# Thresholded depthwise-separable convolution with layer norms and capacity-limited mixture of experts

A Trainium2 kernel in raw Bass, and a series of changes to it. Each change is traced through the code, then its result is given.

The kernel is written with one instruction stream per engine, and semaphores carry every order between them. A first part walks through 16 images in steps of two per pair: at one step, different images, told apart by the lag given to `image`, are being normalised, convolved, masked and turned into rows, with buffers alternating by `q`. PE sums four taps of the depthwise convolution in `psC`, and DVE adds the other five in `conv`; ACT applies activations and sign counts that decide which channels are kept. A search on DVE, ACT and PE then selects tokens for eight experts of 1024 slots each, and PE, ACT and DVE run the experts over gathered rows in two halves. Finally the expert sums are transposed back and added to the kept residual.

## The inputs

The reference program's inputs, by name, type and shape:

~~~text
x: float32 [16, 128, 28, 28]
L0_conv_dw_w: float32 [128, 1, 3, 3]
L0_conv_dw_b: float32 [128]
L0_conv_bn1_g: float32 [128]
L0_conv_bn1_b: float32 [128]
L0_conv_bn1_m: float32 [128]
L0_conv_bn1_v: float32 [128]
L0_conv_pw_w: float32 [128, 128, 1, 1]
L0_conv_pw_b: float32 [128]
L0_conv_bn2_g: float32 [128]
L0_conv_bn2_b: float32 [128]
L0_conv_bn2_m: float32 [128]
L0_conv_bn2_v: float32 [128]
L0_ffn_Wr: float32 [128, 8]
L0_ffn_W1: float32 [8, 128, 512]
L0_ffn_b1: float32 [8, 512]
L0_ffn_W2: float32 [8, 512, 128]
L0_ffn_b2: float32 [8, 128]
~~~

## The kernel

This version passes the check below. Parts that the changes do not touch are left out, as marked.

~~~python
from contextlib import ExitStack
import concourse.bass as bass
from concourse import mybir
ALU = mybir.AluOpType
ACT = mybir.ActivationFunctionType
AX_X = mybir.AxisListType.X
F32 = mybir.dt.float32
F16 = mybir.dt.float16
I32 = mybir.dt.int32
U32 = mybir.dt.uint32
ds = bass.ds
B, C, H, W = 16, 128, 28, 28
HW = H * W
P = 112
TPI = HW // P
TILES = B * TPI
N = B * HW
E, F, CAP = 8, 512, 1024
SB = CAP // 128
FT = F // 128
ROW = C + E
HALF = HW // 2
LINES = H // 2
PW = W + 2
HS = CAP // 2
DW_THRESH, PW_THRESH = 4.0, 0.001
BN_EPS, LN_C_EPS, LN_T_EPS = 1e-5, 1e-6, 1e-5
BANK_TILES = (range(4), range(4, TPI))
PE_TAPS = 4
TAPS = [(dy, dx) for dy in range(3) for dx in range(3)]
DVE_TAPS = len(TAPS) - PE_TAPS
LOOP_FIRST, LOOP_END, LAST_PAIR = 3, B // 2 - 1, B // 2 + 3
ROUNDS = 16
OFFSET = HW / 2
LIMIT = float(CAP - B * OFFSET)
UNROLL = 5
BUFS = 4
ENDS = 4
SECOND = E // 2
# ... lines 40 to 49 left out
def image(pair, u, lag):
    o = u - lag
    img, use = pair * 2 + o, pair + o // 2
    active = not isinstance(pair, int) or 0 <= img < B
    return active, img, o % 2, use
def since(number, first):
    return not isinstance(number, int) or number >= first
def build(nc, x, dw_w, dw_b, bn1_g, bn1_b, bn1_m, bn1_v, pw_w, pw_b, bn2_g, bn2_b, bn2_m, bn2_v,
          Wr, W1, b1, W2, b2, out):
# ... lines 59 to 62 left out
    with ExitStack() as ctx:
        def sb(name, shape, dt=F32):
            return ctx.enter_context(nc.sbuf_tensor(name, shape, dt))
        def sem(name):
            return ctx.enter_context(nc.semaphore(name))
        def pair_of(name):
            return [sem(f"{name}{q}") for q in range(2)]
        rows_dram = nc.dram_tensor("token_rows", (N, ROW), F32).ap()
        y_dram = nc.dram_tensor("moe_sum", (N, C), F32).ap()
        late_dram = nc.dram_tensor("moe_sum_late", (N, C), F32).ap()
# ... lines 73 to 75 left out
        psA, psB, psC, psD = (ctx.enter_context(nc.psum_tensor(f"ps{n}", [128, 2, 512], F32)) for n in "ABCD")
# ... lines 77 to 175 left out
        def ln_region(img):
            return row_tiles if isinstance(img, int) and img in (1, 3) else ln_tiles
        last_tiles = psC[0:P, :, :].rearrange("p a (t c) -> p (a t) c", c=C)
        def row_region(img):
            if isinstance(img, int) and img == B - 1:
                return last_tiles
            return ln_tiles if isinstance(img, int) and img == B - 3 else row_tiles
        hidden_bank = [psB[:, 0, :], psB[:, 1, :], psC[:, 0, :], psC[:, 1, :]]
        def logit_region(img):
            return row_region(img)[:, TPI, 0:TPI * E].rearrange("p (t e) -> p t e", e=E)
# ... lines 186 to 224 left out
        PM = 10
        @block.sync
        def _(sp):
            def load_x(img, q):
                sp.dma_start(x_in[:, q:q + 1, :], x_d[:, ds(img, 1), :]).then_inc(s_xin[q], 16)
# ... lines 230 to 234 left out
            def step(pair, u):
# ... lines 236 to 240 left out
                if on:
                    if since(img, 2):
                        sp.wait_ge(s_x1, img - 1)
                    sp.dma_start(x_res[:, q:q + 1, :], x_d[:, ds(img, 1), :]).then_inc(s_xres[q], 16)
                    if isinstance(img, int) and img == 0:
                        sp.wait_ge(s_const, 1)
                    sp.dma_start(y_t[:, ds(img, 1), :, :].rearrange("p i t c -> p (i t) c"),
# ... lines 248 to 259 left out
            def load_w(e, q):
                sp.dma_start(w1[:, q:q + 1, :], w1_d[:, ds(e, 1), :]).then_inc(s_w1[q], 16)
                sp.dma_start(w2[:, q, :].rearrange("p (t d) -> p t d", d=C),
                             w2_d[:, ds(e, 1), :, :].rearrange("p e t d -> p (e t) d")).then_inc(s_w2[q], 16)
# ... lines 264 to 283 left out
            def load_y(img, k):
                sp.dma_start(y_in[k].rearrange("p (t c) -> p t c", c=C),
                             late_t[:, ds(img, 1), :, :].rearrange("p i t c -> p (i t) c")).then_inc(s_yl[k], 16)
# ... lines 287 to 378 left out
        def _(act):
# ... lines 380 to 384 left out
            def ln_root(img):
                nc.scalar.activation(ln_sm[:, 4, :], ln_sm[:, 3, :], ACT.Sqrt, bias=eps_c[0:P, :],
                                     scale=1.0 / C).then_inc(s_std1, 1)
# ... lines 388 to 391 left out
            def step(pair, u):
                onN, imgN, _, _ = image(pair, u, -1)
                on2, img2, q2, _ = image(pair, u, 2)
                on3, img3, q3, _ = image(pair, u, 3)
                on5, img5, q5, use5 = image(pair, u, 5)
                on, img, q, use = image(pair, u, 0)
                def norm_rows():
                    act.wait_ge(s_sc, img5 + 6)
                    if since(img5, 2):
                        act.wait_ge(s_rows[q5], use5 * 16)
                    for t in range(TPI):
                        ins = nc.scalar.activation(rows[:, q5, t * ROW:t * ROW + C], row_region(img5)[:, t, :], ACT.Identity,
                                                   bias=row_sm[:, 6, t:t + 1], scale=row_sm[:, 5, t:t + 1])
                    ins.then_inc(s_n3, 1)
                def second_activation():
# ... lines 407 to 412 left out
                    if since(img3, 1):
                        act.wait_ge(s_kp2, img3)
                    if on2 and since(img2, 1):
                        act.wait_ge(s_sg1, img2)
                    act.wait_ge(s_h2, img3 * 2 + 2)
                    nc.scalar.activation(signs[:, :], act2[:, q3, :], ACT.Sign, bias=limits[:, 1:2],
                                         accum_out=keep2[:, 0:1]).then_inc(s_sg2, 1)
                def first_signs():
                    if since(img2, 1):
                        act.wait_ge(s_kp1, img2)
                    if on3:
                        act.wait_ge(s_sg2, img3 + 1)
                    act.wait_ge(s_h1, img2 + 1)
                    nc.scalar.activation(signs[:, :], act1[:, q2, :], ACT.Sign, bias=limits[:, 0:1],
                                         accum_out=keep1[:, 0:1]).then_inc(s_sg1, 1)
                def first_activation():
                    if isinstance(img2, int) and img2 == 0:
                        act.wait_ge(s_setup, 1)
                    act.wait_ge(s_tap, img2 + 1)
                    if since(img2, 2):
                        act.wait_ge(s_pw, img2 * 2 - 2)
                    nc.scalar.activation(act1[:, q2, :], conv[:, q2, :], ACT.Relu,
                                         bias=fold[:, 8:9], scale=fold[:, 4:5]).then_inc(s_h1, 1)
                ending = not image(pair, u, 1)[0]
                if ending and on3:
                    second_activation()
                if ending and on2:
                    first_activation()
                    first_signs()
                if on5:
                    norm_rows()
                if on3 and not on and not ending:
                    second_activation()
                if on:
# ... lines 447 to 449 left out
                    for tiles in BANK_TILES:
# ... lines 451 to 453 left out
                        ins.then_inc(s_n1, 1)
                    if isinstance(img, int) and img == 0:
                        act.wait_ge(s_wps, 1)
                        nc.scalar.activation(pw_T[:, :], psB[:, 0, 0:128], ACT.Copy)
                        nc.scalar.activation(b1_T[:, :], psB[:, 0, 128:128 + E * FT], ACT.Copy).then_inc(s_wsb, 1)
                if on3 and on:
                    second_activation()
                if on2 and not ending:
                    first_activation()
                on4, img4, _, _ = image(pair, u, 4)
                def roots():
                    if onN:
                        act.wait_ge(s_mom, imgN + 1)
                        ln_root(imgN)
                    if on4:
                        act.wait_ge(s_mom, img4 + 6)
                        nc.scalar.activation(row_sm[:, 4, :], row_sm[:, 3, :], ACT.Sqrt, bias=eps_t[0:P, :],
                                             scale=1.0 / C).then_inc(s_std3, 1)
                if on4 and not on:
                    roots()
                if on:
                    if isinstance(img, int) and img == 0:
                        act.wait_ge(s_const, 1)
                    if since(img, 2):
# ... lines 478 to 483 left out
                if on:
                    roots()
                if on2 and not ending:
                    first_signs()
            steps(act, step)
            def count_signs(r, last=False):
                act.wait_ge(s_cand, r + 1)
                for column, lo in ((3, 0),) if last else ((3, 0), (2, HALF)):
                    value = 0 if last else column
                    ins = nc.scalar.activation(signs[:, lo:HW] if column == 3 else signs2[:, :], odd_dist[:, lo:HW].bitcast(F32),
                                               ACT.Sign, bias=cand[:, value:value + 1].bitcast(F32), scale=-1.0,
                                               accum_out=sign_sum[:, column:column + 1])
                ins.then_inc(s_sgn, 1)
            def take_logits(a):
                act.wait_ge(s_ltt, a + 1)
                nc.scalar.activation(logits_T[:, a * 4 * P:(a + 1) * 4 * P], psD[0:P, a, 0:4 * P],
                                     ACT.Copy).then_inc(s_ltc, 1)
# ... lines 501 to 513 left out
            def take_turned(e, h):
                act.wait_ge(s_pt, e * 2 + h + 1)
                nc.scalar.activation(picked_T[:, h * HS:(h + 1) * HS], psA[:, h, :], ACT.Copy).then_inc(s_ptc, 1)
            def gate_exps(e):
                for h in range(2):
                    act.wait_ge(s_gat[h][e % BUFS], e // BUFS * (8 * SB) + 8 * SB)
                if since(e, 1):
                    act.wait_ge(s_gt, e)
                act.sem_inc(s_act, 1)
                nc.scalar.activation(gate_e[:, :], picked_in[e % BUFS][:, :, C + e:C + e + 1].rearrange("s b a -> s (b a)"),
                                     ACT.Exp, bias=neg_max[:, ds(e, 1)]).then_inc(s_ge, 1)
            def load_gelu():
                nc.scalar.activation(warm[:, :], eps_c[:, :], ACT.Gelu)
            def gelus(e, h, some=range(FT)):
                for f in some:
                    act.wait_ge(s_l1, e * (2 * FT) + (h * FT + f + 1))
                    act.sem_inc(s_act, 1)
                    nc.scalar.activation(hid[:, f, h * HS:(h + 1) * HS], hidden_bank[f], ACT.Gelu,
                                         bias=b1_T[:, ds(e * FT + f, 1)]).then_inc(s_gelu, 1)
# ... lines 533 to 566 left out
        def _(pe):
            pe.wait_ge(s_ident, 1)
            def turn_weights():
                pe.wait_ge(s_avg, 1)
                pe.wait_ge(s_w, 48)
                nc.tensor.transpose(psB[:, 0, 0:128], pw_raw[:, :], ident[:, :])
                nc.tensor.transpose(psB[:, 0, 128:128 + E * FT], b1_raw[:, :], ident[0:E * FT, 0:E * FT])
                nc.tensor.matmul(psB[:, 0, 384:384 + E], avg[:, :], wr_raw[:, :], start=True, stop=True).then_inc(s_wps, 1)
# ... lines 575 to 584 left out
            def turn_x(img, q, use):
                pe.wait_ge(s_xin[q], use * 16 + 16)
                for a, tiles in enumerate(BANK_TILES):
                    if isinstance(img, int) and img in (2, 3):
                        pe.wait_ge(s_n1, img * 2 + a - 3)
                    elif since(img, 4):
# ... lines 591 to 596 left out
            def step(pair, u):
                onN, imgN, qN, useN = image(pair, u, -1)
                filling = isinstance(imgN, int) and imgN < 4
                if filling:
                    turn_x(imgN, qN, useN)
                on1, img1, q1, use1 = image(pair, u, 1)
                on3, img3, q, use = image(pair, u, 3)
                if on1:
                    if isinstance(img1, int) and img1 == 0:
                        pe.wait_ge(s_setup, 1)
                    pe.wait_ge(s_pad, img1 * 2 + 1)
                    conv_half(img1, q1, 0)
                if on3:
                    pe.wait_ge(s_wm, img3 + 1)
                    if on1:
                        pe.wait_ge(s_pad, img1 * 2 + 2)
                    else:
                        pe.wait_ge(s_h2, img3 * 2)
# ... lines 615 to 618 left out
                if on:
                    if isinstance(img, int) and img == B - 3:
                        pe.wait_ge(s_n1, B * 2)
                    elif isinstance(img, int) and img == B - 1:
                        pe.wait_ge(s_taken, B * 2)
                    elif isinstance(img, int) and img == 0:
                        pe.wait_ge(s_n1, 8)
                    elif since(img, 1):
                        before_it = img - 1 if isinstance(img, int) and img > B - 3 else img
                        pe.wait_ge(s_n3, before_it)
                        pe.wait_ge(s_rl, before_it)
# ... lines 630 to 637 left out
                    ins.then_inc(s_t3, 1)
                if onN and not filling:
                    turn_x(imgN, qN, useN)
                if on1:
                    pe.wait_ge(s_pad, img1 * 2 + 2)
                    conv_half(img1, q1, 1)
                on, img, q, use = image(pair, u, 0)
                if on:
                    if on3:
                        pe.wait_ge(s_h2, img3 * 2 + 2)
                    elif since(img, 1):
# ... lines 649 to 675 left out
            def totals(r):
                pe.wait_ge(s_sgn, r + 1)
                nc.tensor.matmul(psA[:, 0, 0:4], half_same[:, :], sign_sum[:, :], start=True, stop=False)
                pe.wait_ge(s_cnt, r + 1)
                nc.tensor.matmul(psA[:, 0, 0:4], same16[:, :], cnt[:, :], start=False, stop=True).then_inc(s_tot, 1)
# ... lines 681 to 686 left out
            def spread(n, column):
                return nc.tensor.transpose(psB[:, 0, n * 128:(n + 1) * 128], column.to_broadcast([128, 128]), ident[:, :])
# ... lines 689 to 694 left out
            def ties(e):
                pe.wait_ge(s_pm, e * PM + 4)
                nc.tensor.matmul(psD[0:P, 0, 120:122], before[:, :], s_run[:, :, P - 1], start=True, stop=True).then_inc(s_tie1, 1)
            def slot_ranks(e):
                for b in range(SB):
                    if b % 4 == 0:
                        pe.wait_ge(s_own, e * 2 + (b // 4 + 1))
                    ins = nc.tensor.matmul(psD[:, b // 4, (b % 4) * 128:(b % 4) * 128 + P + 1], s_in[:, b * 128:(b + 1) * 128],
                                           s_abs[:, :], start=True, stop=True)
                    if b % 4 == 3:
                        ins.then_inc(s_g, 1)
            def turn_picked(e, h):
                if e == 1:
                    pe.wait_ge(s_yb, 1)
                pe.wait_ge(s_gat[h][e % BUFS], e // BUFS * (8 * SB) + 8 * SB)
                for b in range(4):
                    ins = nc.tensor.transpose(psA[:, h, b * 128:(b + 1) * 128], picked_in[e % BUFS][:, h * 4 + b, 0:C], ident[:, :])
                ins.then_inc(s_pt, 1)
            pe.wait_ge(s_ltc, 2)
            for e in range(2):
                if e:
                    pe.wait_ge(s_idx, e * 2)
                ties(e)
                slot_ranks(e)
            def hidden(e, q, h, after, some=range(FT)):
                pe.wait_ge(s_ptc, e * 2 + h + 1)
                for f in some:
                    if h == 1:
                        pe.wait_ge(s_gelu, e * (2 * FT) + f + 1)
                    elif since(e, 1):
                        if f < 2:
                            pe.wait_ge(s_gelu, e * (2 * FT) + f - 3)
                        else:
                            pe.wait_ge(s_yb, e * 2 + f - 3)
                    nc.tensor.matmul(hidden_bank[f], w1[:, q, f * 128:(f + 1) * 128], picked_T[:, h * HS:(h + 1) * HS],
                                     start=True, stop=True).then_inc(s_l1, 1)
                    if f in after:
                        after[f](2 if e == 0 else e + 3)
            def down(e, q, h):
                first = isinstance(e, int) and e == 0 and h == 0
                pe.wait_ge(s_gelu, FT if first else e * (2 * FT) + (FT + 3 + h))
                for b in range(4):
                    lo = h * HS + b * 128
                    for f in range(FT):
                        ins = nc.tensor.matmul((psA if first else psC)[:, h, b * C:(b + 1) * C], hid[:, f, lo:lo + 128],
                                               w2[:, q, f * C:(f + 1) * C], start=(f == 0), stop=(f == FT - 1))
                ins.then_inc(s_l2, 1)
            def first_ties(e):
                pe.wait_ge(s_idx, e * 2)
                ties(e)
            def first_expert():
                pe.wait_ge(s_idx, 4)
                ties(2)
                turn_picked(0, 0)
                pe.wait_ge(s_w1[0], 16)
                hidden(0, 0, 0, {2: slot_ranks})
                turn_picked(0, 1)
                hidden(0, 0, 1, {}, range(2))
                first_ties(3)
                pe.wait_ge(s_w2[0], 16)
                down(0, 0, 0)
                hidden(0, 0, 1, {}, range(2, FT))
                down(0, 0, 1)
                slot_ranks(3)
                for h in range(2):
                    turn_picked(1, h)
            def expert(e, q, use, ahead, another):
                pe.wait_ge(s_w1[q], use * 16 + 16)
                for h in range(2):
                    if isinstance(e, int) and e == E - 1 and h == 1:
                        for img in range(4, 7):
                            turn_first(img)
                        turn_picked(e, h)
                    slot_work = ({2: first_ties}, {1: slot_ranks})[h] if ahead else {}
                    hidden(e, q, h, slot_work)
                late = e == E - 2
                if another and e < E - 3:
                    for h in range(2):
                        turn_picked(e + 1, h)
                pe.wait_ge(s_w2[q], use * 16 + 16)
                down(e, q, 0)
                down(e, q, 1)
                if e == E - 3:
                    for h in range(2):
                        turn_picked(e + 1, h)
                if late:
                    for img in range(4):
                        turn_first(img)
                    turn_picked(e + 1, 0)
            def turn_first(img):
                if img == 0:
                    pe.wait_ge(s_idx, E * 2)
                pe.wait_ge(s_yf[img % ENDS], img // ENDS * 16 + 16)
                for a, tiles in enumerate(BANK_TILES):
                    if img:
                        pe.wait_ge(s_fk, img * 2 + a - 1)
                    for t in tiles:
                        ins = nc.tensor.transpose(psD[:, a, (t % 4) * P:(t % 4 + 1) * P],
                                                  y_in[img % ENDS][:, t * C:(t + 1) * C], ident[0:P, 0:P])
                    ins.then_inc(s_fd, 1)
            first_expert()
            for e in range(1, E):
                expert(e, e % 2, e // 2, e + 3 < E, e + 1 < E)
            for img in range(7, B):
                turn_first(img)
            pe.wait_ge(s_fk, 2 * B)
            pe.wait_ge(s_gelu, E * 2 * FT)
            pe.wait_ge(s_idx, E * 2)
            pe.wait_ge(s_yr, 2 * E)
            pe.wait_ge(s_yb, 2 * E)
            def turn_back(img, k, turn):
                pe.wait_ge(s_yl[k], turn * 16 + 16)
                if since(img, ENDS):
                    pe.wait_ge(s_fa, img - (ENDS - 1))
                for t in range(TPI):
                    ins = nc.tensor.transpose(end_regions[k][:, t // 4, (t % 4) * P:(t % 4 + 1) * P],
                                              y_in[k][:, t * C:(t + 1) * C], ident[0:P, 0:P])
                ins.then_inc(s_ft, 1)
            for k in range(ENDS):
                turn_back(k, k, 0)
            with pe.Fori(1, B // ENDS) as turn:
                for k in range(ENDS):
                    turn_back(turn * ENDS + k, k, turn)
        @block.vector
        def _(dve):
            def stats(region, lo, s_math, img, s_turned):
                for a, tiles in enumerate(BANK_TILES):
                    dve.wait_ge(s_turned, img * 2 + a + 1)
                    for t in tiles:
                        ins = nc.vector.bn_stats(st[:, lo + t, :], region[:, t, :])
                ins.then_inc(s_math, 1)
            def columns(on_ln, on_row):
                return slice(0 if on_ln else TPI, 2 * TPI if on_row else TPI)
            def moments_a(ln, row, cols):
                if ln is not None:
                    dve.wait_ge(s_m1, ln + 1)
                if row is not None:
                    dve.wait_ge(s_m3, row + 1)
                nc.vector.tensor_tensor(sm[:, 1, cols], st[:, cols, 1], st[:, cols, 4], ALU.subtract)
                nc.vector.tensor_tensor(sm[:, 2, cols], st[:, cols, 2], st[:, cols, 5], ALU.add)
                nc.vector.tensor_tensor(sm[:, 0, cols], st[:, cols, 1], st[:, cols, 4], ALU.add).then_inc(s_ma, 1)
            def moments_b(number, cols):
                dve.wait_ge(s_ma, number + 1)
                nc.vector.scalar_tensor_tensor(sm[:, 1, cols], sm[:, 1, cols], C / 4.0, sm[:, 1, cols], ALU.mult, ALU.mult)\
                    .then_inc(s_mb, 1)
            def moments_c(number, cols):
                dve.wait_ge(s_mb, number + 1)
                nc.vector.tensor_tensor(sm[:, 3, cols], sm[:, 1, cols], sm[:, 2, cols], ALU.add).then_inc(s_mom, 1)
            def inverse(ln, row, cols):
                if ln is not None:
                    dve.wait_ge(s_std1, ln + 1)
                if row is not None:
                    dve.wait_ge(s_std3, row + 1)
                nc.vector.reciprocal(sm[:, 5, cols], sm[:, 4, cols]).then_inc(s_inv, 1)
            def shift(number, cols):
                dve.wait_ge(s_inv, number + 1)
                nc.vector.scalar_tensor_tensor(sm[:, 6, cols], sm[:, 0, cols], -0.5, sm[:, 5, cols], ALU.mult, ALU.mult)\
                    .then_inc(s_sc, 1)
            def tap(q, n, h, first):
                dy, dx = TAPS[PE_TAPS + n]
                y0, lines = (h * LINES, LINES) if first else (0, H)
                o = conv[:, q, y0 * W:(y0 + lines) * W].rearrange("c (h w) -> c h w", w=W)
                acc = psC[:, h, 0:HALF].rearrange("c (h w) -> c h w", w=W) if first else o
                return nc.vector.scalar_tensor_tensor(o, x_pad_v[:, q, y0 + dy:y0 + dy + lines, dx:dx + W],
                                                      taps_w[:, PE_TAPS + n:PE_TAPS + n + 1], acc, ALU.mult, ALU.add)
            def first_tap(img, q, h):
                dve.wait_ge(s_conv, img * 2 + h + 1)
                if since(img, 2):
                    dve.wait_ge(s_h1, img - 1)
                tap(q, 0, h, True).then_inc(s_taken, 1)
            def later_tap(img, q, n):
                if n == 1:
                    dve.wait_ge(s_taken, img * 2 + 2)
                else:
                    dve.wait_ge(s_tapn, img * (DVE_TAPS - 2) + n - 1)
                tap(q, n, 0, False).then_inc(s_tapn if n < DVE_TAPS - 1 else s_tap, 1)
            pv = prm[:, 0:8].rearrange("c (n k) -> c k n", k=4)
            def setup_first():
                dve.wait_ge(s_prm, 16 * 11)
                nc.vector.tensor_scalar(fold[:, 0:2], pv[:, 3, :], BN_EPS, None, ALU.add).then_inc(s_bnv, 1)
                nc.vector.tensor_tensor(fold[:, 6:8], prm[:, 8:10], pv[:, 2, :], ALU.subtract).then_inc(s_tiny, 1)
            def setup_rest():
                dve.wait_ge(s_bns, 1)
                nc.vector.reciprocal(fold[:, 10:12], fold[:, 2:4]).then_inc(s_tiny, 1)
                dve.wait_ge(s_tiny, 2)
                nc.vector.tensor_tensor(fold[:, 4:6], fold[:, 10:12], pv[:, 0, :], ALU.mult).then_inc(s_tiny, 1)
                dve.wait_ge(s_tiny, 3)
                nc.vector.tensor_tensor(fold[:, 8:10], fold[:, 6:8], fold[:, 4:6], ALU.mult).then_inc(s_tiny, 1)
                dve.wait_ge(s_tiny, 4)
                nc.vector.tensor_tensor(fold[:, 8:10], fold[:, 8:10], pv[:, 1, :], ALU.add)
                dve.wait_ge(s_const, 1)
                for n in range(PE_TAPS):
                    nc.vector.tensor_scalar(tap_diag[:, n, :], ident[:, :], taps_w[:, n:n + 1], None, ALU.mult)
                nc.vector.tensor_scalar(mod_i[:, :], mod_i[:, :], E - 1, None, ALU.bitwise_and).then_inc(s_tiny, 1)
                nc.vector.tensor_scalar(cand[:, :], round_bits[:, :], 29, None, ALU.logical_shift_left).then_inc(s_cand, 1)
                nc.vector.tensor_scalar(round_bits[:, :], round_bits[:, :], 27, None, ALU.logical_shift_left).then_inc(s_bits, 1)
                nc.vector.tensor_scalar(part_i[:, 1:2], part_i[:, 0:1], B - 1, None, ALU.bitwise_and)
                nc.vector.tensor_scalar(part_i[:, 2:3], part_i[:, 0:1], 4, None, ALU.logical_shift_right).then_inc(s_tiny, 1)
                dve.wait_ge(s_tiny, 6)
                nc.vector.scalar_tensor_tensor(tile_col[:, :], part_i[:, 1:2], float(TPI), part_i[:, 2:3], ALU.mult, ALU.add)\
                    .then_inc(s_tiny, 1)
                dve.wait_ge(s_tiny, 7)
                nc.vector.tensor_scalar(before[:, :], tile_row[:, :], tile_col[:, :], None, ALU.is_gt)
                nc.vector.tensor_copy(s_abs[:, P:P + 1], tile_col[:, :])
                nc.vector.tensor_scalar(same_expert[:, :], mod_i[:, :], 0, None, ALU.is_equal)
                nc.vector.tensor_scalar(same16[:, :], mod_i[:, :], 0, None, ALU.is_equal)
                nc.vector.tensor_scalar(half_same[:, :], mod_i[:, :], 0, 0.5, ALU.is_equal, ALU.mult)
                dve.wait_ge(s_wps, 1)
                dve.wait_ge(s_wsb, 1)
                nc.vector.tensor_tensor(wr_c[:, :], wr_raw[:, :], psB[:, 0, 384:384 + E], ALU.subtract).then_inc(s_setup, 1)
            def step(pair, u):
                on0, img0, q0, _ = image(pair, u, 0)
                on1, img1, q1, _ = image(pair, u, 1)
                on2, img2, q2, _ = image(pair, u, 2)
                on3, img3, q3, use3 = image(pair, u, 3)
                on4, img4, q4, _ = image(pair, u, 4)
                on5, img5, q5, use5 = image(pair, u, 5)
                def keep_first():
                    dve.wait_ge(s_sg1, img3 + 1)
                    nc.vector.tensor_scalar(keep1[:, 1:2], keep1[:, 0:1], 0.5 - HW, None, ALU.is_gt).then_inc(s_kp1, 1)
                def mask_weights():
                    dve.wait_ge(s_kp1, img3 + 1)
                    if since(img3, 2):
                        dve.wait_ge(s_pw, img3 * 2 - 2)
                    if isinstance(img3, int) and img3 == 0:
                        dve.wait_ge(s_wsb, 1)
                    nc.vector.tensor_scalar(pw_masked[:, q3, :], pw_T[:, :], keep1[:, 1:2], None, ALU.mult).then_inc(s_wm, 1)
                onN, imgN, _, _ = image(pair, u, -1)
                now = columns(on0, on5)
                now_ln, now_row = img0 if on0 else None, img5 if on5 else None
                new = columns(onN, on4)
                new_ln, new_row = imgN if onN else None, img4 if on4 else None
                def keep_second():
                    dve.wait_ge(s_sg2, img3 + 1)
                    nc.vector.tensor_scalar(keep2[:, 1:2], keep2[:, 0:1], 0.5 - HW, None, ALU.is_gt).then_inc(s_kp2, 1)
                def residual_sum():
                    dve.wait_ge(s_kp2, img3 + 1)
                    dve.wait_ge(s_xres[q3], use3 * 16 + 16)
                    if since(img3, 2):
                        dve.wait_ge(s_t3, img3 * 2 - 2)
                        dve.wait_ge(s_x1c[q3], use3 * 16)
                    nc.vector.scalar_tensor_tensor(x1[:, q3, :], act2[:, q3, :], keep2[:, 1:2], x_res[:, q3, :],
                                                   ALU.mult, ALU.add).then_inc(s_x1, 1)
                if on3 and not on1:
                    if on2:
                        later_tap(img2, q2, 1)
                    keep_first()
                    mask_weights()
                if on0 or on5:
                    inverse(now_ln, now_row, now)
                if on5:
                    dve.wait_ge(s_inv, img0 + 1)
                    inv = row_sm[:, 5, :].unsqueeze(2).to_broadcast([P, TPI, E])
                    lg = logits[:, :].rearrange("p (t k) -> p t k", t=TPI)[:, :, ds(img5 * E, E)]
                    nc.vector.tensor_tensor(lg, logit_region(img5), inv, ALU.mult)
                    if since(img5, 2):
                        dve.wait_ge(s_rows[q5], use5 * 16)
                    nc.vector.tensor_tensor(rows[:, q5, :].rearrange("p (t c) -> p t c", c=ROW)[:, :, C:ROW],
                                            logit_region(img5), inv, ALU.mult).then_inc(s_rl, 1)
                    dve.wait_ge(s_rl, img5 + 1)
                if on0 or on5:
                    shift(img0, now)
                if on0 and isinstance(img0, int) and img0 == 0:
                    setup_rest()
                if on2 and (on1 or not on3):
                    later_tap(img2, q2, 1)
                if on3 and on1:
                    keep_first()
                if on3 and on1:
                    mask_weights()
                if on2:
                    later_tap(img2, q2, 2)
                    later_tap(img2, q2, 3)
                if onN and on4:
                    stats(row_region(img4), TPI, s_m3, img4, s_t3)
                if on2:
                    later_tap(img2, q2, 4)
                if onN:
                    stats(ln_region(imgN), 0, s_m1, imgN, s_t1)
                    moments_a(new_ln, new_row, new)
                    if not on1:
                        moments_b(img0 + 1, new)
                        moments_c(img0 + 1, new)
                if on1:
                    first_tap(img1, q1, 0)
                    if onN:
                        moments_b(img0 + 1, new)
                if on3:
                    keep_second()
                if onN and on1:
                    moments_c(img0 + 1, new)
                if on3:
                    residual_sum()
                if on4 and not onN:
                    stats(row_region(img4), TPI, s_m3, img4, s_t3)
                    moments_a(None, img4, new)
                if on1:
                    first_tap(img1, q1, 1)
                if on4 and not onN:
                    moments_b(img0 + 1, new)
                    moments_c(img0 + 1, new)
            stats(ln_region(0), 0, s_m1, 0, s_t1)
            moments_a(0, None, columns(True, False))
            moments_b(0, columns(True, False))
            moments_c(0, columns(True, False))
            setup_first()
            steps(dve, step)
            la = psA[:, 0, 0:4 * P]
            lb = psA[:, 1, 0:3 * P]
            dve.wait_ge(s_sp, 1)
            nc.vector.reduce_max(bmax[:, 0:1], la, AX_X)
            nc.vector.reduce_max(bmax[:, 1:2], lb, AX_X).then_inc(s_sdi, 1)
            dve.wait_ge(s_sdi, 1)
            nc.vector.tensor_tensor(bmax[:, 0:1], bmax[:, 0:1], bmax[:, 1:2], ALU.max).then_inc(s_sd, 1)
            dve.wait_ge(s_sp, 2)
            nc.vector.tensor_reduce(mrow[:, 1, 0:E], psB[0:1, 0, 0:128].rearrange("a (i e) -> a e i", e=E), AX_X, ALU.max)\
                .then_inc(s_sdi, 1)
            dve.wait_ge(s_sdi, 2)
            nc.vector.tensor_copy(mrow[:, 2, :].rearrange("a (i e) -> a i e", e=E),
                                  mrow[:, 1, 0:E].unsqueeze(1).to_broadcast([1, B, E])).then_inc(s_sd, 1)
            dve.wait_ge(s_sp, 3)
            nc.vector.tensor_copy(mcol[:, :], psB[:, 0, 128:129]).then_inc(s_sdi, 1)
            dve.wait_ge(s_sdi, 3)
            nc.vector.tensor_scalar(dist[:, 0:4 * P], la, mcol[:, :], -1.0, ALU.subtract, ALU.mult)
            nc.vector.tensor_scalar(dist[:, 4 * P:HW], lb, mcol[:, :], -1.0, ALU.subtract, ALU.mult).then_inc(s_sd, 1)
            dve.wait_ge(s_sd, 3)
            nc.vector.tensor_scalar(odd_dist[:, :], dist[:, :].bitcast(I32), 1, None, ALU.bitwise_or).then_inc(s_odd, 1)
            def count(column, value, n, offset):
                return nc.vector.tensor_scalar(junk[:, column, 0:n], dist[:, 0:n], value.bitcast(F32), -offset, ALU.is_lt, ALU.add,
                                               accum_out=cnt[:, column:column + 1])
            sums = psA[:, 0, 0:4]
            def search_round(r):
                dve.wait_ge(s_cand, r + 1)
                count(1, cand[:, 1:2], HW, OFFSET)
                count(2, cand[:, 2:3], HALF, OFFSET / 2).then_inc(s_cnt, 1)
                dve.wait_ge(s_bits, r + 1)
                nc.vector.tensor_tensor(nested[:, :, :], cand[:, :].unsqueeze(1).to_broadcast([128, 4, 4]),
                                        round_bits[:, :].unsqueeze(2).to_broadcast([128, 4, 4]), ALU.bitwise_or).then_inc(s_nest, 1)
                dve.wait_ge(s_nest, r + 1)
                dve.wait_ge(s_tot, r + 1)
                nc.vector.scalar_tensor_tensor(fitting[:, :, :], sums.unsqueeze(1).to_broadcast([128, 4, 4]), LIMIT,
                                               nested[:, :, :].bitcast(F32), ALU.is_lt, ALU.mult).then_inc(s_fit, 1)
                nc.vector.tensor_scalar(round_bits[:, :], round_bits[:, :], 2, None, ALU.logical_shift_right).then_inc(s_bits, 1)
                dve.wait_ge(s_fit, r + 1)
                nc.vector.reduce_max(cand[:, :].bitcast(F32), fitting[:, :, :], AX_X).then_inc(s_cand, 1)
            with dve.Fori(0, (ROUNDS - 1) // UNROLL) as turn:
                for k in range(UNROLL):
                    search_round(turn * UNROLL + k)
            dve.wait_ge(s_cand, ROUNDS)
            count(1, cand[:, 2:3], HW, OFFSET).then_inc(s_cnt, 1)
            dve.wait_ge(s_sp, 4)
            nc.vector.reciprocal(tcol[:, 3:4], psB[:, 1, 0:1]).then_inc(s_sd, 1)
            dve.wait_ge(s_tot, ROUNDS)
            nc.vector.tensor_scalar(lacking[:, 1:4], psA[:, 0, 1:4], -1.0, LIMIT, ALU.mult, ALU.add).then_inc(s_end, 1)
            nc.vector.scalar_tensor_tensor(fitting[:, 0, 0:1], psA[:, 0, 1:2], LIMIT, cand[:, 2:3].bitcast(F32),
                                           ALU.is_lt, ALU.mult).then_inc(s_end, 1)
            dve.wait_ge(s_end, 1)
            nc.vector.scalar_tensor_tensor(lacking[:, 0:1], lacking[:, 1:2], 0.0, lacking[:, 3:4], ALU.is_le, ALU.mult)\
# ... lines 1053 to 1062 left out
            def col(n, e):
                return bc[0:P, n, ds(e, 1)]
# ... lines 1065 to 1084 left out
            def slots_c(e):
                for h in range(2):
                    slots = slice(h * HS, h * HS + HS)
                    dve.wait_ge(s_pm, e * PM + 7)
                    nc.vector.tensor_scalar(s_from[:, slots], slot_row[:, slots], s_edge[:, 0:1], None, ALU.is_ge)
                    dve.wait_ge(s_pm, e * PM + 8)
                    nc.vector.tensor_scalar(s_to[:, slots], slot_row[:, slots], s_edge[:, 1:2], None, ALU.is_lt).then_inc(s_pm, 1)
                    dve.wait_ge(s_pm, e * PM + 9 + h)
                    nc.vector.tensor_tensor(s_in[:, slots], s_from[:, slots], s_to[:, slots], ALU.mult).then_inc(s_own, 1)
# ... lines 1094 to 1110 left out
            def bias_out(e, h):
                dve.wait_ge(s_l2, e * 2 + h + 1)
                sums = psA if isinstance(e, int) and e == 0 and h == 0 else psC
                nc.vector.tensor_tensor(y_sum[:, 4 * h:4 * h + 4, :], sums[:, h, :].rearrange("s (b d) -> s b d", d=C),
                                        b2_rows[:, ds(e, 1), :].to_broadcast([128, 4, C]), ALU.add).then_inc(s_yb, 1)
            def weigh(e, q, use, h):
                dve.wait_ge(s_gt, e + 1)
                dve.wait_ge(s_yb, e * 2 + h + 1)
                if since(e, 2):
                    dve.wait_ge(s_sca[q], use * (16 * SB))
                nc.vector.tensor_tensor(y_rows[:, q, 4 * h:4 * h + 4, :], y_sum[:, 4 * h:4 * h + 4, :],
                                        gate[:, 4 * h:4 * h + 4].unsqueeze(2).to_broadcast([128, 4, C]), ALU.mult).then_inc(s_yr, 1)
# ... lines 1123 to 1147 left out
            def add_first(img):
                for a, (lo, n) in enumerate(((0, 4 * P), (4 * P, 3 * P))):
                    dve.wait_ge(s_fd, img * 2 + a + 1)
                    kept = x1_all[:, img * HW + lo:img * HW + lo + n]
                    nc.vector.tensor_tensor(kept, psD[:, a, 0:n], kept, ALU.add).then_inc(s_fk, 1)
# ... lines 1153 to 1162 left out
            def add_up(img, k, turn):
                dve.wait_ge(s_ft, img + 1)
                if since(img, ENDS):
                    dve.wait_ge(s_fo[k], turn * 16)
                for a, (lo, n) in enumerate(((0, 4 * P), (4 * P, 3 * P))):
                    ins = nc.vector.tensor_tensor(o_img[k][:, 0, lo:lo + n], end_regions[k][:, a, 0:n],
                                                  x1_all[:, ds(img * HW + lo, n)], ALU.add)
                ins.then_inc(s_fa, 1)
# ... lines 1171 to 1175 left out
_INS = ['x', 'L0_conv_dw_w', 'L0_conv_dw_b', 'L0_conv_bn1_g', 'L0_conv_bn1_b', 'L0_conv_bn1_m', 'L0_conv_bn1_v',
        'L0_conv_pw_w', 'L0_conv_pw_b', 'L0_conv_bn2_g', 'L0_conv_bn2_b', 'L0_conv_bn2_m', 'L0_conv_bn2_v',
        'L0_ffn_Wr', 'L0_ffn_W1', 'L0_ffn_b1', 'L0_ffn_W2', 'L0_ffn_b2']
_OUTS = [((B, C, H, W), 'float32')]
def kernel(**inputs):
# ... lines 1181 to 1186 left out
    for name in _INS:
        a = _np.ascontiguousarray(inputs[name])
        arrays[f"in_{name}_dram"] = a
        args.append(nc.dram_tensor(f"in_{name}_dram", a.shape, _mybir.dt.from_np(a.dtype), kind="ExternalInput").ap())
    for i, (shape, dtype) in enumerate(_OUTS):
        dt = _mybir.dt.from_np(_np.dtype(dtype))
        args.append(nc.dram_tensor(f"out_{i}_dram", shape, dt, kind="ExternalOutput").ap())
# ... lines 1194 to 1198 left out
~~~

## The check

Each version is built for the chip and then run in the instruction-level simulator with its race detector on. The run must end, and the outputs must be finite and agree with the reference within bounds. A version can fail by a data race (a PSUM bank conflict among them), a semaphore race, a deadlock, NaN or inf, wrong values, a read of memory that it has not written, or a refusal by the build. The simulator fills memory that was never written with NaN and refuses most reads of bytes that still belong to an earlier tile.

## Change 1, to the kernel above

This one passes the check and is taken as given; some later changes start from it.

~~~diff
--- before.py
+++ after.py
@@ -767,16 +767,13 @@
                         turn_picked(e, h)
                     slot_work = ({2: first_ties}, {1: slot_ranks})[h] if ahead else {}
                     hidden(e, q, h, slot_work)
-                late = e == E - 2
-                if another and e < E - 3:
+                late = isinstance(e, int) and e == E - 2
+                if another and not late:
                     for h in range(2):
                         turn_picked(e + 1, h)
                 pe.wait_ge(s_w2[q], use * 16 + 16)
                 down(e, q, 0)
                 down(e, q, 1)
-                if e == E - 3:
-                    for h in range(2):
-                        turn_picked(e + 1, h)
                 if late:
                     for img in range(4):
                         turn_first(img)
~~~

## Change 2, on top of change 1

~~~diff
--- before.py
+++ after.py
@@ -934,6 +934,7 @@
                                                    ALU.mult, ALU.add).then_inc(s_x1, 1)
                 if on3 and not on1:
                     if on2:
+                        first_tap(img2, q2, 1)
                         later_tap(img2, q2, 1)
                     keep_first()
                     mask_weights()
~~~

The change adds `first_tap(img2, q2, 1)` before `later_tap(img2, q2, 1)` in the branch `on3 and not on1`, and leaves `first_tap(img1, q1, 1)` near the step's end. Two things are to be checked: whether the `s_taken` wait in `later_tap` covers every write of `conv` that it reads, and whether `psC[:, 1, :]` still holds that image's sums when the added tap reads it.

Let s = pair * 2 + u. The branch `on3 and not on1` with `on2` true occurs only at s = 17, where img2 is 15 and q2 is 1. At s = 16 the two calls for `img1` had already run both halves of image 15, so `s_taken` stands at 16 * 2 = 32 before the branch. In `later_tap`, `dve.wait_ge(s_taken, img * 2 + 2)` also asks for 32. The added tap writes columns 392 to 783 of `conv[:, 1, :]` and makes increment 33. The next instruction reads all 784 columns under a wait that was met without it. The Trainium skill's VectorE page states that the drain between Vector instructions does not make a read-after-write safe; a semaphore between the two does. The read of `conv` is therefore unordered: a data race.

`conv_half` is called only under `on1`, false at s = 17, and the rows put in `last_tiles` come from image 15's `residual_sum`, which DVE runs at s = 18, so `psC[:, 1, :]` still holds image 15's sums, and no image 17 refills its `x_pad_v` slot. The tap recomputes the same numbers, so a stale read on a chip would match; the check's ordering rule is still broken.

Verdict: it fails with a data race.

Result: the version failed with a data race.

~~~text
RaceCondition: Single-core race (core 0)
READ(conv) without proper synchronization with prior op WRITE(conv) which is DVE instruction #522, but this READ is only synchronized with DVE instructions through #520.
Prior Instruction I-3969 : DVE TensorScalarPtr wait:S[act1_ready]>=14 out=[dt.float32@conv_set+1176:[[1568, 128], [1, 392]]] in=[dt.float32@x_pad_set+1351:[[1800, 128], [30, 14], [1, 28]], dt.float32@taps_w_set+4:[[9, 128], [1, 1]], dt.float32@psC_set+512:[[1024, 128], [1, 392]]] op0=AluOpType.mult reverse0=False op1=AluOpType.add reverse1=False apply_transpose=False is_tensor_scalar_addr=False is_scalar_tensor_tensor=True is_tensor_tensor_scan=False negate_second_output=False  update:S[conv_taken]++1
[cut]
~~~

## Change 3, on top of change 1

~~~diff
--- before.py
+++ after.py
@@ -939,6 +939,8 @@
                     mask_weights()
                 if on0 or on5:
                     inverse(now_ln, now_row, now)
+                if on2 and (on1 or not on3):
+                    first_tap(img2, q2, 1)
                 if on5:
                     dve.wait_ge(s_inv, img0 + 1)
                     inv = row_sm[:, 5, :].unsqueeze(2).to_broadcast([P, TPI, E])
~~~

The change adds `first_tap(img2, q2, 1)` after `inverse` when `on2 and (on1 or not on3)`, and leaves `first_tap(img1, q1, 1)` near the step's end. Two things are to be checked: whether an `s_taken` count of img * 2 + 2 is reached only when both halves of that image's `conv` are final, and whether `psC[:, 1, :]` still holds image `img2` when the added tap reads it.

At pair * 2 + u = 2, img2 is 0 and img1 is 1. The two taps of the step before left `s_taken` at 2, which is img * 2 + 2 for image 0. The added tap rewrites columns 392 to 783 of `conv[:, 0, :]` and raises the count to 3. `later_tap(img2, q2, 1)` waits for 2, so its read of `conv` is not ordered behind that rewrite. This is one fault, but the added tap's own read comes before it.

`acc = psC[:, h, 0:HALF]` has no `q` index, so image 1's second half lands in the bank that held image 0's. PE calls `conv_half(img1, q1, 1)` in its own step 2, where `on3` is false and the `s_wm` wait is skipped. The added tap waits for `s_conv` at 2, a value still met when image 1 has made it 4. Two `s_taken` increments per image, the scale of `pe.wait_ge(s_taken, B * 2)`, already mark image 0 as taken. DVE's read and PE's write of `psC[:, 1, :]` are unordered: a bank collision under the skill's PSUM page.

Verdict: it fails with a data race.

Result: the version failed with a data race.

~~~text
PsumBankConflict: PSUM bank conflict (core 0): DVE READ(psC) and the earlier PE WRITE(psC) both use PSUM bank 5, partitions 0-31, and nothing orders them: the earlier instruction is PE instruction #61 and engine DVE is only synchronized with PE instructions through #46. Two engines may not access one 2048-byte PSUM bank within the same 32-partition quadrant at the same time, reads included and whether or not their bytes overlap (here partitions 0-127 on PE and 0-127 on DVE): the bank is one single-ported RAM per partition and the hardware does not arbitrate. On trn2 the NEFF runs to completion and NRT reports TRAINIUM_NC_ERROR_TYPE_PSUM_COLLISION (NRT_EXEC_COMPLETED_WITH_ERR, code 1004), a colliding read can return corrupted data and a colliding Activation or DVE write is mostly dropped; measured for every pairing of a PE write, an Activation read or write and a DVE read or write in one block, clean across quadrants and across banks. Order the two with a semaphore wait, or put them on different banks. (neuron-cc's scheduler fences such pairs, in a pass concourse does not run; Tile serializes the accesses to each PSUM bank.)
[cut]
~~~

## Change 4, to the kernel above

~~~diff
--- before.py
+++ after.py
@@ -937,11 +937,14 @@
                                                    ALU.mult, ALU.add).then_inc(s_x1, 1)
                 if on3 and not on1:
                     if on2:
+                        first_tap(img2, q2, 1)
                         later_tap(img2, q2, 1)
                     keep_first()
                     mask_weights()
                 if on0 or on5:
                     inverse(now_ln, now_row, now)
+                if on2 and (on1 or not on3):
+                    first_tap(img2, q2, 1)
                 if on5:
                     dve.wait_ge(s_inv, img0 + 1)
                     inv = row_sm[:, 5, :].unsqueeze(2).to_broadcast([P, TPI, E])
@@ -951,17 +954,18 @@
                         dve.wait_ge(s_rows[q5], use5 * 16)
                     nc.vector.tensor_tensor(rows[:, q5, :].rearrange("p (t c) -> p t c", c=ROW)[:, :, C:ROW],
                                             logit_region(img5), inv, ALU.mult).then_inc(s_rl, 1)
+                if on3 and on1:
+                    keep_first()
+                if on5:
                     dve.wait_ge(s_rl, img5 + 1)
                 if on0 or on5:
                     shift(img0, now)
                 if on0 and isinstance(img0, int) and img0 == 0:
                     setup_rest()
+                if on3 and on1:
+                    mask_weights()
                 if on2 and (on1 or not on3):
                     later_tap(img2, q2, 1)
-                if on3 and on1:
-                    keep_first()
-                if on3 and on1:
-                    mask_weights()
                 if on2:
                     later_tap(img2, q2, 2)
                     later_tap(img2, q2, 3)
@@ -988,8 +992,6 @@
                 if on4 and not onN:
                     stats(row_region(img4), TPI, s_m3, img4, s_t3)
                     moments_a(None, img4, new)
-                if on1:
-                    first_tap(img1, q1, 1)
                 if on4 and not onN:
                     moments_b(img0 + 1, new)
                     moments_c(img0 + 1, new)
~~~

The change moves the second-half `first_tap` into the following step, puts `keep_first` before `shift`, and puts `mask_weights` before `later_tap(img2, q2, 1)`. Two things are to be checked: whether `s_sg1` can reach img3 + 1 without the `s_sc` increment that `shift` makes, and whether every image gets exactly one second-half `first_tap` while its `psC[:, 1, :]` and `x_pad_v` data are intact.

With s = pair * 2 + u, the moved `keep_first` runs for s = 3 to 16 and waits for `s_sg1` at s - 2, which `first_signs` reaches in ACT's step s - 1. There `norm_rows`, where active, asks `s_sc` for img5 + 6 = s, `roots` asks `s_mom` for s + 1, `first_activation` asks `s_tap` for s - 2, and `first_signs` asks `s_kp1` for s - 3. DVE supplies all of these by the end of its step s - 1. The held `shift` makes increment s + 1, so no circle forms.

`on2 and (on1 or not on3)` covers s = 2 to 16, images 0 to 14; the early branch covers s = 17, image 15. `s_taken` keeps its order, half 0 then half 1, so each threshold names the same tap. From image 1, PE passes `pe.wait_ge(s_wm, img3 + 1)`, raised after the tap, before the next `conv_half(img1, q1, 1)`; `last_tiles` waits for 32. For image 0 no printed wait orders PE's next write behind the old tap, so a left-out one does in the kernel above; from the old place to the new one DVE raises only `s_inv`, which the printed code waits for on DVE alone, so a wait for `s_taken` at 2 or for any later increment still covers the tap. Every `x_pad_v` pixel read is read again by that step's later taps, so a refill ordered behind those is behind this one.

Verdict: it passes the check.

Result: the version passed the check.
